# A change to a kernel

A Trainium2 kernel in Tile for eight cores. Each change is traced through the code before it is run; then its result is given, and at the end why.

## The inputs

From the reference program:

~~~python
kernel_name = 'mk_recurrent_d1_jaxref_r8_5aaa19'
_drawn_inputs = setup_float32
def setup_float32(seed: int=0):
    np.random.seed(seed)
    _w = jnp.asarray
    def _L0_attn_setup():
        import jax, jax.numpy as jnp
        import numpy as np
        KEY_DIM = 128
        SCALE = KEY_DIM ** (-0.5)
        key = jax.random.key(0)
        k1, k2, k3, k4 = jax.random.split(key, 4)
        B, S, E = (4, 256, 128)
        x = jax.random.normal(k1, (B, S, E), dtype=jnp.float32)
        WQ = jax.random.normal(k2, (KEY_DIM, E), dtype=jnp.float32) * E ** (-0.5)
        WK = jax.random.normal(k3, (KEY_DIM, E), dtype=jnp.float32) * E ** (-0.5)
        WV = jax.random.normal(k4, (KEY_DIM, E), dtype=jnp.float32) * E ** (-0.5)
        return {'x': x, 'WQ': WQ, 'WK': WK, 'WV': WV}
    _L0_attn_in = _L0_attn_setup()
    def _L0_ffn_setup():
        import jax, jax.numpy as jnp
        import numpy as np
        EPS = 1e-06
        N_EXPERTS = 8
        def _rms_norm(x, scale, eps=EPS):
            mean_sq = jnp.mean(x.astype(jnp.float32) ** 2, axis=-1, keepdims=True)
            s = scale.astype(jnp.float32) * jax.lax.rsqrt(mean_sq + eps)
            return x * s.astype(x.dtype)
        def _dist2(x, y):
            nx = jnp.sum(x ** 2, axis=-1)[..., :, None]
            ny = jnp.sum(y ** 2, axis=-1)[..., None, :]
            return nx + ny - 2.0 * (x @ y.T)
        key = jax.random.key(0)
        ks = jax.random.split(key, 5)
        dim, hidden, E = (128, 256, N_EXPERTS)
        x = jax.random.normal(ks[0], (4, 256, dim), dtype=jnp.float32)
        scale = jnp.ones((dim,), dtype=jnp.float32)
        centroids = jax.random.normal(ks[1], (E, dim), dtype=jnp.float32)
        up_w = jax.random.normal(ks[2], (E, dim, hidden * 2), dtype=jnp.float32) * dim ** (-0.5)
        down_w = jax.random.normal(ks[3], (E, hidden, dim), dtype=jnp.float32) * hidden ** (-0.5)
        return {'x': x, 'scale': scale, 'centroids': centroids, 'up_w': up_w, 'down_w': down_w}
    _L0_ffn_in = _L0_ffn_setup()
    _d = {'L0_attn_x': _L0_attn_in['x'], 'L0_attn_WQ': _L0_attn_in['WQ'], 'L0_attn_WK': _L0_attn_in['WK'], 'L0_attn_WV': _L0_attn_in['WV'], 'L0_ffn_scale': _L0_ffn_in['scale'], 'L0_ffn_centroids': _L0_ffn_in['centroids'], 'L0_ffn_up_w': _L0_ffn_in['up_w'], 'L0_ffn_down_w': _L0_ffn_in['down_w']}
    _x0 = _d['L0_attn_x']
    _d['L0_attn_x'] = jax.random.normal(jax.random.fold_in(jax.random.key(0), 1), (4, 512, 128), dtype=_x0.dtype)
    del _x0
    return _d
def setup_float32(seed=0):
    import zlib
    import numpy as np
    out = dict(_drawn_inputs(seed))
    spreads = {'L0_ffn_scale': (1.0, 0.2)}
    factors = {}
    for name, (base, spread) in spreads.items():
        noise = np.random.default_rng([zlib.crc32(name.encode()), seed]).standard_normal(out[name].shape)
        drawn = base * np.exp(spread * noise) if base else spread * noise
        out[name] = jnp.asarray(drawn.astype(out[name].dtype))
    for name, factor in factors.items():
        out[name] = (out[name] * factor).astype(out[name].dtype)
    return out
def setup_inputs():
    return {k: jnp.asarray(v).astype(jnp.bfloat16) for k, v in setup_float32(0).items()}
~~~

## The kernel

This version passes the check below.

~~~python
from contextlib import ExitStack
import concourse.bass as bass
import concourse.tile as tile
from concourse import mybir
from concourse.libnrt import PhysicalAddress
from concourse.replica_groups import get_dma_mask_from_physical
BF = mybir.dt.bfloat16
F32 = mybir.dt.float32
ALU = mybir.AluOpType
ACT = mybir.ActivationFunctionType
AX = mybir.AxisListType
NEG = -1.0e30
SCALE = 128.0 ** -0.5
def input_shard_spec():
    return {"L0_attn_x": (("core_a", "core_b"), None, None)}
def kernel(tc, ins, outs):
    nc = tc.nc
    x, out = ins["L0_attn_x"], outs[0]
    wq, wk, wv = ins["L0_attn_WQ"], ins["L0_attn_WK"], ins["L0_attn_WV"]
    scale, cent = ins["L0_ffn_scale"], ins["L0_ffn_centroids"]
    up, down = ins["L0_ffn_up_w"], ins["L0_ffn_down_w"]
    mm = nc.tensor.matmul
    dve, act, gp, pe = nc.vector, nc.scalar, nc.gpsimd, nc.tensor
    with ExitStack() as es:
        pool = es.enter_context(tc.sbuf_pool(name="sb", bufs=1))
        ps = es.enter_context(tc.psum_pool(name="ps", bufs=1))
        def sb(shape, dt, name):
            return pool.tile(shape, dt, name=name)
        def bank(tag, name, dt=F32):
            return ps.tile([128, 512 if dt == F32 else 1024], dt, name=name, tag=tag)
        def fl(ap):
            return ap.rearrange("p a b -> p (a b)")
        every = [sb([128, 8, 128], BF, f"every{i}") for i in range(2)]
        res = [sb([128, 128], BF, f"res{i}") for i in range(2)]
        with tc.manual_schedule():
            x_sb = sb([128, 4, 128], BF, "x_sb")
            cent_sb = sb([128, 128], BF, "cent_sb")
            sc_d = sb([128, 1], BF, "sc_d")
            wqk = sb([128, 2, 128], BF, "wqk")
            wv_sb = sb([128, 128], BF, "wv_sb")
            up_sb = sb([128, 8, 512], BF, "up_sb")
            dn_sb = sb([128, 8, 2, 128], BF, "dn_sb")
            one = sb([128, 128], BF, "one")
            dve.memset(one[:], 1.0)
            dve.memset(cent_sb[:], 0.0)
            nc.sync.dma_start(out=x_sb[:].rearrange("p (h q) e -> p h (q e)", q=2), in_=x.rearrange("b (h p q) e -> p (b h) (q e)", p=128, q=2))
            act.preload_act_table_set("natural_log_exp_and_others")
            act.dma_start(out=sc_d[:], in_=scale.rearrange("(d o) -> d o", o=1))
            nc.sync.dma_start(out=cent_sb[0:8, :], in_=cent[:, :])
            act.dma_start(out=wqk[:, 0, :], in_=wq[:, :])
            nc.sync.dma_start(out=wqk[:, 1, :], in_=wk[:, :])
            nc.sync.dma_start(out=up_sb[:, 0:4], in_=up[0:4].rearrange("e d h -> d e h"))
            nc.sync.dma_start(out=wv_sb[:], in_=wv[:, :])
            nc.sync.dma_start(out=up_sb[:, 4:8], in_=up[4:8].rearrange("e d h -> d e h"))
            nc.sync.dma_start(out=dn_sb[:], in_=down.rearrange("e (p k) d -> p e k d", k=2))
            zero = sb([128, 128], BF, "zero")
            dve.memset(zero[:], 0.0)
            cneg = sb([128, 128], BF, "cneg")
            dve.memset(cneg[:], -1.0 / 128)
            hneg = sb([128, 128], BF, "hneg")
            dve.memset(hneg[:], -0.5)
            eps = sb([128, 1], F32, "eps")
            dve.memset(eps[:], 1e-11)
            mhalf = sb([128, 2], F32, "mhalf")
            dve.memset(mhalf[:], -0.5)
            vpar = dve.partition_id() % 2
            ident = sb([128, 128], BF, "ident")
            gp.affine_select(out=ident[:], in_=one[:], pattern=[[1, 128]], compare_op=ALU.is_equal, fill=0.0, base=0, channel_multiplier=-1)
            mS = sb([128, 3, 128], BF, "mS")
            for k, op in ((0, ALU.is_gt), (1, ALU.is_ge)):
                gp.affine_select(out=mS[:, k], in_=zero[:], pattern=[[-1, 128]], compare_op=op, fill=NEG, base=0, channel_multiplier=1)
            cmat = sb([128, 128], BF, "cmat")
            gp.affine_select(out=cmat[:], in_=cneg[:], pattern=[[1, 128]], compare_op=ALU.not_equal, fill=1.0 - 1.0 / 128, base=0, channel_multiplier=-1)
            ident2 = sb([128, 128], BF, "ident2")
            gp.tensor_scalar(ident2[:], ident[:], 2.0, None, ALU.mult)
            scf = sb([128, 1], F32, "scf")
            gp.tensor_copy(scf[:], sc_d[:])
            own = lambda i: bass.ds(vpar + 2 * i, 1)
            xv = x_sb[:].rearrange("p (i q) d -> p i q d", q=2)
            warm_t = bank("P2", "warm")
            def warm(n, w=512, wt=None):
                for _ in range(n):
                    mm((wt or warm_t)[:, 0:w].rearrange("p (a b) -> p a b", b=128), lhsT=one[:], rhs=one[:].rearrange("p (a b) -> p a b", a=1).broadcast_to([128, w // 128, 128]), start=True, stop=True)
            warm(4)
            S = [bank(f"S{i}", f"S{i}") for i in range(2)]
            def prefill(i, q):
                c = 256 * i + 128 * q
                mm(S[i][:, c:c + 128], lhsT=ident[:], rhs=mS[:, 1 + q, :], start=(q == 0), stop=False, skip_group_check=True)
            xl = sb([128, 4, 128], BF, "xl")
            st = sb([128, 4, 6], F32, "st")
            mv = sb([128, 4, 2], F32, "mv")
            chl = sb([128, 2, 8], BF, "chl")
            ct = sb([128, 8], BF, "ct")
            sq = sb([128, 8], F32, "sq")
            shl = sb([128, 2, 8], BF, "shl")
            xoT = sb([128, 2, 128], BF, "xoT")
            cT = sb([128, 2, 8], BF, "cT")
            lnv = sb([128, 2], F32, "lnv")
            rr = sb([128, 2], F32, "rr")
            rp = sb([128, 2], F32, "rp")
            ve = sb([128, 4], F32, "ve")
            rs = sb([128, 4], F32, "rs")
            w2 = sb([128, 2, 8], F32, "w2")
            lg = sb([128, 2, 8], F32, "lg")
            lmax = sb([128, 2, 1], F32, "lmax")
            oh = sb([128, 2, 8], BF, "oh")
            xr = sb([128, 2, 128], BF, "xr")
            xn = sb([128, 4, 128], BF, "xn")
            xrT = sb([128, 2, 128], BF, "xrT")
            xnT = sb([128, 4, 128], BF, "xnT")
            wvT = sb([128, 128], BF, "wvT")
            A = sb([128, 128], BF, "A")
            M = sb([128, 2, 8, 128], BF, "M")
            xre = sb([128, 2, 8, 128], BF, "xre")
            zT = sb([128, 256], BF, "zT")
            nm = sb([128, 2], F32, "nm")
            def rstd(e, j0):
                gp.tensor_scalar(ve[:, j0:j0 + 2], mv[:, j0:j0 + 2, 1], 1e-5, None, ALU.add)
                gp.tensor_tensor(rs[:, j0:j0 + 2], ve[:, j0:j0 + 2], mhalf[:], ALU.pow)
            def rms(eng, i):
                eng.tensor_scalar(xr[:, i], xl[:, i], mv[:, i, 0:1], rr[:, i:i + 1], ALU.subtract, ALU.mult)
            dve.tensor_copy(mS[:, 2], mS[:, bass.ds(vpar, 1), :])
            dve.bn_stats(out=st[:, 0], in_=x_sb[:, own(0), :])
            dve.bn_stats(out=st[:, 1], in_=x_sb[:, own(1), :])
            dve.bn_aggr(out=mv[:, 0], in_=st[:, 0])
            dve.tensor_copy(xl[:, 0:2].rearrange("p i (q d) -> p i q d", q=1), xv[:, :, bass.ds(vpar, 1), :])
            prefill(0, 0)
            prefill(0, 1)
            warm(1, 512)
            p_c = bank("P0", "p_c", BF)
            pe.transpose(p_c[:, 0:8], cent_sb[:], ident[:, 0:8])
            p_c2 = bank("P4", "p_c2", BF)
            pe.transpose(p_c2[:, 0:8], cent_sb[:], ident[:, 0:8])
            act.activation(shl[:, 0], p_c2[:, 0:8], ACT.Square)
            act.copy(ct[:], p_c2[:, 0:8])
            dve.tensor_tensor(chl[:, 0], p_c[:, 0:8], sc_d[:].broadcast_to([128, 8]), ALU.mult)
            dve.bn_aggr(out=mv[:, 1], in_=st[:, 1])
            dve.scalar_tensor_tensor(chl[:, 1], p_c[:, 0:8], scf[:], chl[:, 0], ALU.mult, ALU.subtract)
            dve.tensor_tensor(sq[:], ct[:], ct[:], ALU.mult)
            dve.tensor_copy(xl[:, 2:4].rearrange("p i (q d) -> p i q d", q=1), xv[:, :, bass.ds(vpar * -1 + 1, 1), :])
            dve.tensor_tensor(shl[:, 1], sq[:], shl[:, 0], ALU.subtract)
            rstd(gp, 0)
            act.activation(lnv[:], mv[:, 0:2, 1], ACT.Ln, bias=eps[:], scale=1.0 + 1e-6)
            act.activation(rp[:], lnv[:], ACT.Exp, scale=0.5)
            warm(1, 384)
            p_x = bank("P1", "p_x", BF)
            for i in range(2):
                pe.transpose(p_x[:, 128 * i:128 * i + 128], xl[:, i], ident[:])
            p_m = bank("P5", "p_m")
            p_n = bank("P3", "p_n")
            for k in range(2):
                mm(p_m[:, 0:8], lhsT=cmat[:], rhs=chl[:, k], start=(k == 0), stop=(k == 1))
            prefill(1, 0)
            for k in range(2):
                mm(p_n[:, 0:8], lhsT=hneg[:], rhs=shl[:, k], start=(k == 0), stop=(k == 1))
            prefill(1, 1)
            warm(1, 128)
            p_a = bank("P4", "p_a")
            mm(p_a[:, 0:128], lhsT=wqk[:, 0], rhs=wqk[:, 1], start=True, stop=True)
            act.copy(fl(xoT[:]), p_x[:, 0:256])
            dve.tensor_copy(cT[:, 0], p_m[:, 0:8])
            dve.reciprocal(rr[:], rp[:])
            dve.tensor_tensor(cT[:, 1], p_m[:, 0:8], cT[:, 0], ALU.subtract)
            rms(dve, 0)
            dve.bn_stats(out=st[:, 2], in_=xl[:, 2])
            rms(gp, 1)
            p_l = bank("P5", "p_l")
            for i in range(2):
                for k in range(2):
                    mm(p_l[:, 8 * i:8 * i + 8], lhsT=xoT[:, i], rhs=cT[:, k], start=(k == 0), stop=(k == 1))
            warm(1, 128)
            for i in range(2):
                act.activation(w2[:, i], p_n[:, 0:8], ACT.Copy, scale=rp[:, i:i + 1])
            act.copy(A[:], p_a[:, 0:128])
            act.preload_act_table_set("exp_and_others")
            dve.tensor_tensor(lg[:], p_l[:, 0:16].rearrange("p (i e) -> p i e", i=2), w2[:], ALU.add)
            warm2 = bank("P0", "warm2")
            tiles = {"p_r": bank("P1", "p_r", BF), "S0": S[0], "S1": S[1]}
            warm(1, 128, warm2)
            pe.transpose(tiles["p_r"][:, 0:128], xr[:, 0], ident[:])
            warm(4, 128, warm2)
            def pt(name, dt=F32):
                if name not in tiles:
                    tiles[name] = bank(tags[name], name, dt)
                return tiles[name]
            tg = sb([128, 2, 2, 128], F32, "tg")
            ug = sb([128, 2, 2, 128], F32, "ug")
            ac = sb([128, 2, 2, 128], BF, "ac")
            ae = sb([128, 2, 2, 8, 128], BF, "ae")
            gf = sb([128, 2, 128], BF, "gf")
            o_sb = sb([128, 2, 128], BF, "o_sb")
            rsum = sb([128, 2], F32, "rsum")
            rinv = sb([128, 2], F32, "rinv")
            pr = sb([128, 2, 4, 128], BF, "pr")
            pT = sb([128, 2, 4, 128], BF, "pT")
            uT = sb([128, 2, 128], BF, "uT")
            engines = {"A": act, "D": dve, "G": gp, "P": pe}
            def copy(eng, dst, src, scale=None):
                if eng is act:
                    act.activation(dst, src, ACT.Copy, scale=1.0 if scale is None else scale)
                elif scale is None:
                    eng.tensor_copy(dst, src)
                else:
                    eng.tensor_scalar(dst, src, scale, None, ALU.mult)
            def bn(e, j):
                dve.bn_stats(out=st[:, j], in_=xl[:, j])
            def agg(e, j):
                dve.bn_aggr(out=mv[:, j], in_=st[:, j])
            def gate_max(e):
                dve.tensor_reduce(lmax[:, :, 0], lg[:], AX.X, ALU.max)
            def one_hot(e):
                dve.tensor_tensor(oh[:], lg[:], lmax[:].broadcast_to([128, 2, 8]), ALU.is_ge)
            def norm(e, j):
                e.tensor_scalar(xn[:, j], xl[:, j], mv[:, j, 0:1], rs[:, j:j + 1], ALU.subtract, ALU.mult)
            def norm_t(e, j):
                pe.transpose(pt("p_xo" if j < 2 else "p_xt", BF)[:, 128 * (j % 2):128 * (j % 2) + 128], xn[:, j], ident[:])
            def norm_tc(e, h):
                copy(e, xnT[:, h:4:2], pt("p_xt" if h else "p_xo")[:, 0:256].rearrange("p (j t) -> p j t", j=2))
            def rms_t(e, i):
                pe.transpose(pt("p_r")[:, 128 * i:128 * i + 128], xr[:, i], ident[:])
            def rms_tc(e, i):
                copy(e, xrT[:, i], pt("p_r")[:, 128 * i:128 * i + 128], scf[:])
            def mask(e, i, e0):
                for k in range(4):
                    pe.transpose(pt(f"pm{i}{e0}", BF)[:, 128 * k:128 * k + 128], oh[:, i, e0 + k:e0 + k + 1].broadcast_to([128, 128]), ident[:])
            def mask_c(e, i, e0):
                copy(e, fl(M[:, i, e0:e0 + 4]), pt(f"pm{i}{e0}")[:, 0:512])
            def masked_in(e, i, e0, n, psum=False):
                s_ = slice(e0, e0 + n)
                m = pt(f"pm{i}0")[:, 128 * e0:128 * (e0 + n)].rearrange("p (e t) -> p e t", e=n) if psum else M[:, i, s_]
                dve.tensor_tensor(xre[:, i, s_], xrT[:, i:i + 1].broadcast_to([128, n, 128]), m, ALU.mult)
            def up_proj(e, i, k, e0, n):
                h = pt(f"h{i}{k}")
                for x_ in range(e0, e0 + n):
                    for v in (1, 0):
                        mm(h[:, 128 * v:128 * v + 128], lhsT=up_sb[:, x_, 256 * v + k:256 * v + 256:2], rhs=xre[:, i, x_], start=(x_ == 0 and v == 1), stop=(x_ == 7), skip_group_check=True)
            def tanh_g(e, i, k):
                act.activation(tg[:, i, k], pt(f"h{i}{k}")[:, 128:256], ACT.Tanh, scale=0.5)
            def gate(e, i, k):
                dve.scalar_tensor_tensor(ug[:, i, k], tg[:, i, k], 1.0, pt(f"h{i}{k}")[:, 128:256], ALU.add, ALU.mult)
            def gated(e, i, k):
                dve.tensor_tensor(ac[:, i, k], ug[:, i, k], pt(f"h{i}{k}")[:, 0:128], ALU.mult)
            def masked_act(e, i, k, e0, n):
                e.tensor_tensor(ae[:, i, k, e0:e0 + n], ac[:, i, k:k + 1].broadcast_to([128, n, 128]), M[:, i, e0:e0 + n], ALU.mult)
            def skip_add(e, i):
                mm(pt(f"py{i}")[:, 0:128], lhsT=ident2[:], rhs=xn[:, i], start=True, stop=False, skip_group_check=True)
            left = [16, 16]
            def down_proj(e, i, k, e0, n):
                for x_ in range(e0, e0 + n):
                    left[i] -= 1
                    mm(pt(f"py{i}")[:, 0:128], lhsT=ae[:, i, k, x_], rhs=dn_sb[:, x_, k], start=False, stop=(left[i] == 0), skip_group_check=True)
            nk = (256, 512)
            def query(e):
                mm(pt("p_z")[:, 0:256].rearrange("p (i t) -> p i t", i=2), lhsT=A[:], rhs=xnT[:, 0:4:2], start=True, stop=True)
            def query_c(e):
                copy(e, zT[:], pt("p_z")[:, 0:256], SCALE)
            def scores(e, i):
                mm(S[i][:, 0:nk[i]], lhsT=zT[:, 128 * i:128 * i + 128], rhs=fl(xnT[:])[:, 0:nk[i]], start=False, stop=True, skip_group_check=True)
            def row_max(e, i):
                dve.tensor_reduce(nm[:, i:i + 1], S[i][:, 0:nk[i]], AX.X, ALU.max, negate=True)
            def softmax_exp(e, i):
                act.activation(fl(pr[:, i])[:, 0:nk[i]], S[i][:, 0:nk[i]], ACT.Exp, bias=nm[:, i:i + 1], accum_out=rsum[:, i:i + 1])
            def recip(e, i):
                dve.reciprocal(rinv[:, i:i + 1], rsum[:, i:i + 1])
            def prob_t(e, i):
                for j in range(2 * i + 2):
                    pe.transpose(pt(f"pp{i}", BF)[:, 128 * j:128 * j + 128], pr[:, i, j], ident[:])
            def prob_tc(e, i):
                copy(e, fl(pT[:, i])[:, 0:nk[i]], pt(f"pp{i}")[:, 0:nk[i]])
            def mix(e, i):
                for j in range(2 * i + 2):
                    mm(pt(f"pu{i}")[:, 0:128], lhsT=xn[:, (0, 2, 1, 3)[j]], rhs=pT[:, i, j], start=(j == 0), stop=(j == 2 * i + 1))
            def mix_c(e, i):
                copy(e, uT[:, i], pt(f"pu{i}")[:, 0:128])
            def value_t(e):
                pe.transpose(pt("p_wv", BF)[:, 0:128], wv_sb[:], ident[:])
            def value_tc(e):
                copy(e, wvT[:], pt("p_wv")[:, 0:128])
            def attend(e, i):
                mm(pt(f"po{i}")[:, 0:128], lhsT=uT[:, i], rhs=wvT[:], start=True, stop=True)
            def attend_c(e, i):
                copy(e, o_sb[:, i], pt(f"po{i}")[:, 0:128], rinv[:, i:i + 1])
            def silu(e, i):
                act.activation(gf[:, i], pt(f"py{i}")[:, 0:128], ACT.Silu, scale=0.5)
            def gate_out(e, i):
                dve.tensor_tensor(gf[:, i], gf[:, i], o_sb[:, i], ALU.mult)
            def add_x(e, i):
                dve.tensor_tensor(res[i][:], gf[:, i], xl[:, i], ALU.add)
            tags = dict(item.split(":") for item in """
                pm00:P0 pm04:P5 pm10:P4 pm14:P3 h01:P2 h00:P1 p_xo:P5 p_wv:P4 p_xt:P3 p_z:P5 h11:P4 py0:P3 py1:P2 h10:P5
                pp0:S0 pp1:S1 pu0:S0 po0:P4 pu1:S1 po1:S1
            """.split())
            order = """
                gate_max()D one_hot()D mask(0,0)P bn(3)D rms_tc(0)D mask(0,4)P agg(2)D rms_t(1)P agg(3)D mask(1,0)P mask(1,4)P
                mask_c(0,4)A masked_in(0,0,2,1)D up_proj(0,1,0,2)P norm(1)G mask_c(1,0)A rstd(2)G rms_tc(1)D mask_c(1,4)A
                norm(2)G masked_in(0,2,2,1)D up_proj(0,0,0,2)P norm(0)D masked_in(0,4,4)D norm_t(1)P up_proj(0,1,2,2)P
                norm(3)D norm_t(0)P up_proj(0,0,2,2)P mask_c(0,0)D value_t()P norm_tc(0)A up_proj(0,1,4,4)P masked_in(1,0,4)D
                value_tc()D norm_t(2)P tanh_g(0,1)A gate(0,1)D masked_in(1,4,4)D norm_t(3)P query()P up_proj(0,0,4,4)P
                query_c()A up_proj(1,1,0,4)P norm_tc(1)A gated(0,1)D scores(0)P skip_add(0)P scores(1)P masked_act(0,1,4,2)G
                tanh_g(0,0)A up_proj(1,1,4,4)P gate(0,0)D row_max(0)D softmax_exp(0)A row_max(1)D tanh_g(1,1)A softmax_exp(1)A
                gated(0,0)D skip_add(1)P up_proj(1,0,0,4)P prob_t(0)P up_proj(1,0,4,4)P gate(1,1)D recip(0)D
                masked_act(0,1,6,2)G prob_t(1)P prob_tc(0)A masked_act(0,1,0,4)D mix(0)P gated(1,1)D tanh_g(1,0)A
                masked_act(0,0,4,2)G masked_act(0,0,6,2)G masked_act(0,0,0,4)D mix_c(0)A down_proj(0,1,4,2)P
                down_proj(0,0,4,2)P down_proj(0,1,6,2)P recip(1)D down_proj(0,0,6,2)P silu_table()A attend(0)P
                masked_act(1,1,6,2)G gate(1,0)D down_proj(0,1,0,4)P prob_tc(1)D masked_act(1,1,4,2)G gated(1,0)D mix(1)P
                masked_act(1,1,0,4)D masked_act(1,0,0,4)D down_proj(0,0,0,4)P down_proj(1,1,0,4)P attend_c(0)D
                down_proj(1,1,6,2)P down_proj(1,0,0,4)P down_proj(1,1,4,2)P mix_c(1)A attend(1)P masked_act(1,0,6,2)D
                masked_act(1,0,4,2)G down_proj(1,0,6,2)P down_proj(1,0,4,2)P silu(0)A attend_c(1)A silu(1)A gate_out(0)D
                add_x(0)D gate_out(1)D add_x(1)D
            """
            def silu_table(e):
                act.preload_act_table(ACT.Silu)
            steps = {f.__name__: f for f in (rstd, silu_table, bn, agg, gate_max, one_hot, norm, norm_t, norm_tc, rms_t, rms_tc, mask, mask_c, masked_in, up_proj, tanh_g, gate, gated, masked_act, skip_add, down_proj, query, query_c, scores, row_max, softmax_exp, recip, prob_t, prob_tc, mix, mix_c, value_t, value_tc, attend, attend_c, silu, gate_out, add_x)}
            for item in order.split():
                name, rest = item.split("(")
                args, eng = rest.split(")")
                steps[name](engines[eng], *[int(a) for a in args.split(",") if a])
        ov = out.rearrange("b (i p q) e -> i p b (q e)", p=128, i=2)
        with tc.collective(replica_groups=[list(range(8))], shared_outs=[t[:] for t in every], sems=2) as cc:
            for arm in tc.SwitchCoreId([mybir.EngineType.Pool, mybir.EngineType.SP], n=128):
                lgc = arm.logical
                base = lgc - lgc % 8
                r = lgc % 8
                k = int(arm)
                chip = range(k - k % 8, k - k % 8 + 8)
                dst = [q for q in chip if PhysicalAddress.from_phys(q).to_logical() == base][0]
                pa = PhysicalAddress.from_phys(dst)
                mask = get_dma_mask_from_physical(k, dst)
                n = sum(bin(get_dma_mask_from_physical(q, dst)).count("1") for q in chip)
                for i in range(2):
                    cc.remote_dma(every[i][:, r, :], res[i][:], remote_sem=cc.sems[i], pid=pa.pnc, routing_id=pa.rid, dma_engine_mask=mask)
                if r == 0:
                    for i in range(2):
                        cc.wait_inc(cc.sems[i], n, acquire=[every[i][:]])
                        nc.sync.dma_start(out=ov[i], in_=every[i][:].rearrange("p (b q) e -> p b (q e)", b=4))
~~~

## The check

Each version is built for the chip and then run in the instruction-level simulator with its race detector on. The run must end, and the outputs must be finite and agree with the reference within bounds. A version can fail by a data race, a semaphore race, a deadlock, NaN or inf, wrong values, a read of memory that it has not written, or a refusal by the build. The simulator fills memory that was never written with NaN and refuses most reads of bytes that still belong to an earlier tile. Tile gives a tile its slot at its first write; tiles of one tag take their slots in the order in which the code first writes them, while other ready work may be reordered; a deadlock over slots is found when the kernel is built.

## Change 1, to the kernel above

~~~diff
--- before.py
+++ after.py
@@ -40,8 +40,10 @@
             wv_sb = sb([128, 128], BF, "wv_sb")
             up_sb = sb([128, 8, 512], BF, "up_sb")
             dn_sb = sb([128, 8, 2, 128], BF, "dn_sb")
-            one = sb([128, 128], BF, "one")
-            dve.memset(one[:], 1.0)
+            ones = sb([128, 512], BF, "ones")
+            dve.memset(ones[:, 0:128], 1.0)
+            dve.memset(ones[:, 128:512], 1.0)
+            one = ones[:, 0:128]
             dve.memset(cent_sb[:], 0.0)
             nc.sync.dma_start(out=x_sb[:].rearrange("p (h q) e -> p h (q e)", q=2), in_=x.rearrange("b (h p q) e -> p (b h) (q e)", p=128, q=2))
             act.preload_act_table_set("natural_log_exp_and_others")
@@ -49,14 +51,14 @@
             nc.sync.dma_start(out=cent_sb[0:8, :], in_=cent[:, :])
             act.dma_start(out=wqk[:, 0, :], in_=wq[:, :])
             nc.sync.dma_start(out=wqk[:, 1, :], in_=wk[:, :])
+            nc.sync.dma_start(out=wv_sb[:], in_=wv[:, :])
             nc.sync.dma_start(out=up_sb[:, 0:4], in_=up[0:4].rearrange("e d h -> d e h"))
-            nc.sync.dma_start(out=wv_sb[:], in_=wv[:, :])
             nc.sync.dma_start(out=up_sb[:, 4:8], in_=up[4:8].rearrange("e d h -> d e h"))
             nc.sync.dma_start(out=dn_sb[:], in_=down.rearrange("e (p k) d -> p e k d", k=2))
             zero = sb([128, 128], BF, "zero")
             dve.memset(zero[:], 0.0)
-            cneg = sb([128, 128], BF, "cneg")
-            dve.memset(cneg[:], -1.0 / 128)
+            mone = sb([128, 128], BF, "mone")
+            dve.memset(mone[:], -1.0)
             hneg = sb([128, 128], BF, "hneg")
             dve.memset(hneg[:], -0.5)
             eps = sb([128, 1], F32, "eps")
@@ -69,38 +71,41 @@
             mS = sb([128, 3, 128], BF, "mS")
             for k, op in ((0, ALU.is_gt), (1, ALU.is_ge)):
                 gp.affine_select(out=mS[:, k], in_=zero[:], pattern=[[-1, 128]], compare_op=op, fill=NEG, base=0, channel_multiplier=1)
-            cmat = sb([128, 128], BF, "cmat")
-            gp.affine_select(out=cmat[:], in_=cneg[:], pattern=[[1, 128]], compare_op=ALU.not_equal, fill=1.0 - 1.0 / 128, base=0, channel_multiplier=-1)
             ident2 = sb([128, 128], BF, "ident2")
             gp.tensor_scalar(ident2[:], ident[:], 2.0, None, ALU.mult)
             scf = sb([128, 1], F32, "scf")
             gp.tensor_copy(scf[:], sc_d[:])
             own = lambda i: bass.ds(vpar + 2 * i, 1)
             xv = x_sb[:].rearrange("p (i q) d -> p i q d", q=2)
-            warm_t = bank("P2", "warm")
-            def warm(n, w=512, wt=None):
+            fill_t = bank("P5", "fill")
+            def warm(n, w=512):
                 for _ in range(n):
-                    mm((wt or warm_t)[:, 0:w].rearrange("p (a b) -> p a b", b=128), lhsT=one[:], rhs=one[:].rearrange("p (a b) -> p a b", a=1).broadcast_to([128, w // 128, 128]), start=True, stop=True)
+                    mm(fill_t[:, 0:w], lhsT=one[:], rhs=ones[:, 0:w], start=True, stop=True)
             warm(4)
             S = [bank(f"S{i}", f"S{i}") for i in range(2)]
             def prefill(i, q):
                 c = 256 * i + 128 * q
                 mm(S[i][:, c:c + 128], lhsT=ident[:], rhs=mS[:, 1 + q, :], start=(q == 0), stop=False, skip_group_check=True)
+            dve.tensor_copy(mS[:, 2], mS[:, bass.ds(vpar, 1), :])
+            for i in range(2):
+                prefill(i, 0)
+                prefill(i, 1)
             xl = sb([128, 4, 128], BF, "xl")
             st = sb([128, 4, 6], F32, "st")
             mv = sb([128, 4, 2], F32, "mv")
             chl = sb([128, 2, 8], BF, "chl")
-            ct = sb([128, 8], BF, "ct")
+            c2 = sb([128, 8], F32, "c2")
             sq = sb([128, 8], F32, "sq")
             shl = sb([128, 2, 8], BF, "shl")
             xoT = sb([128, 2, 128], BF, "xoT")
-            cT = sb([128, 2, 8], BF, "cT")
             lnv = sb([128, 2], F32, "lnv")
             rr = sb([128, 2], F32, "rr")
-            rp = sb([128, 2], F32, "rp")
+            nbx = sb([128, 2], F32, "nbx")
             ve = sb([128, 4], F32, "ve")
             rs = sb([128, 4], F32, "rs")
-            w2 = sb([128, 2, 8], F32, "w2")
+            nb = sb([128, 4], F32, "nb")
+            w2 = sb([128, 2, 2, 8], F32, "w2")
+            uw = sb([128, 2, 8], F32, "uw")
             lg = sb([128, 2, 8], F32, "lg")
             lmax = sb([128, 2, 1], F32, "lmax")
             oh = sb([128, 2, 8], BF, "oh")
@@ -110,75 +115,11 @@
             xnT = sb([128, 4, 128], BF, "xnT")
             wvT = sb([128, 128], BF, "wvT")
             A = sb([128, 128], BF, "A")
-            M = sb([128, 2, 8, 128], BF, "M")
+            M = sb([128, 2, 4, 128], BF, "M")
             xre = sb([128, 2, 8, 128], BF, "xre")
             zT = sb([128, 256], BF, "zT")
             nm = sb([128, 2], F32, "nm")
-            def rstd(e, j0):
-                gp.tensor_scalar(ve[:, j0:j0 + 2], mv[:, j0:j0 + 2, 1], 1e-5, None, ALU.add)
-                gp.tensor_tensor(rs[:, j0:j0 + 2], ve[:, j0:j0 + 2], mhalf[:], ALU.pow)
-            def rms(eng, i):
-                eng.tensor_scalar(xr[:, i], xl[:, i], mv[:, i, 0:1], rr[:, i:i + 1], ALU.subtract, ALU.mult)
-            dve.tensor_copy(mS[:, 2], mS[:, bass.ds(vpar, 1), :])
-            dve.bn_stats(out=st[:, 0], in_=x_sb[:, own(0), :])
-            dve.bn_stats(out=st[:, 1], in_=x_sb[:, own(1), :])
-            dve.bn_aggr(out=mv[:, 0], in_=st[:, 0])
-            dve.tensor_copy(xl[:, 0:2].rearrange("p i (q d) -> p i q d", q=1), xv[:, :, bass.ds(vpar, 1), :])
-            prefill(0, 0)
-            prefill(0, 1)
-            warm(1, 512)
-            p_c = bank("P0", "p_c", BF)
-            pe.transpose(p_c[:, 0:8], cent_sb[:], ident[:, 0:8])
-            p_c2 = bank("P4", "p_c2", BF)
-            pe.transpose(p_c2[:, 0:8], cent_sb[:], ident[:, 0:8])
-            act.activation(shl[:, 0], p_c2[:, 0:8], ACT.Square)
-            act.copy(ct[:], p_c2[:, 0:8])
-            dve.tensor_tensor(chl[:, 0], p_c[:, 0:8], sc_d[:].broadcast_to([128, 8]), ALU.mult)
-            dve.bn_aggr(out=mv[:, 1], in_=st[:, 1])
-            dve.scalar_tensor_tensor(chl[:, 1], p_c[:, 0:8], scf[:], chl[:, 0], ALU.mult, ALU.subtract)
-            dve.tensor_tensor(sq[:], ct[:], ct[:], ALU.mult)
-            dve.tensor_copy(xl[:, 2:4].rearrange("p i (q d) -> p i q d", q=1), xv[:, :, bass.ds(vpar * -1 + 1, 1), :])
-            dve.tensor_tensor(shl[:, 1], sq[:], shl[:, 0], ALU.subtract)
-            rstd(gp, 0)
-            act.activation(lnv[:], mv[:, 0:2, 1], ACT.Ln, bias=eps[:], scale=1.0 + 1e-6)
-            act.activation(rp[:], lnv[:], ACT.Exp, scale=0.5)
-            warm(1, 384)
-            p_x = bank("P1", "p_x", BF)
-            for i in range(2):
-                pe.transpose(p_x[:, 128 * i:128 * i + 128], xl[:, i], ident[:])
-            p_m = bank("P5", "p_m")
-            p_n = bank("P3", "p_n")
-            for k in range(2):
-                mm(p_m[:, 0:8], lhsT=cmat[:], rhs=chl[:, k], start=(k == 0), stop=(k == 1))
-            prefill(1, 0)
-            for k in range(2):
-                mm(p_n[:, 0:8], lhsT=hneg[:], rhs=shl[:, k], start=(k == 0), stop=(k == 1))
-            prefill(1, 1)
-            warm(1, 128)
-            p_a = bank("P4", "p_a")
-            mm(p_a[:, 0:128], lhsT=wqk[:, 0], rhs=wqk[:, 1], start=True, stop=True)
-            act.copy(fl(xoT[:]), p_x[:, 0:256])
-            dve.tensor_copy(cT[:, 0], p_m[:, 0:8])
-            dve.reciprocal(rr[:], rp[:])
-            dve.tensor_tensor(cT[:, 1], p_m[:, 0:8], cT[:, 0], ALU.subtract)
-            rms(dve, 0)
-            dve.bn_stats(out=st[:, 2], in_=xl[:, 2])
-            rms(gp, 1)
-            p_l = bank("P5", "p_l")
-            for i in range(2):
-                for k in range(2):
-                    mm(p_l[:, 8 * i:8 * i + 8], lhsT=xoT[:, i], rhs=cT[:, k], start=(k == 0), stop=(k == 1))
-            warm(1, 128)
-            for i in range(2):
-                act.activation(w2[:, i], p_n[:, 0:8], ACT.Copy, scale=rp[:, i:i + 1])
-            act.copy(A[:], p_a[:, 0:128])
-            act.preload_act_table_set("exp_and_others")
-            dve.tensor_tensor(lg[:], p_l[:, 0:16].rearrange("p (i e) -> p i e", i=2), w2[:], ALU.add)
-            warm2 = bank("P0", "warm2")
-            tiles = {"p_r": bank("P1", "p_r", BF), "S0": S[0], "S1": S[1]}
-            warm(1, 128, warm2)
-            pe.transpose(tiles["p_r"][:, 0:128], xr[:, 0], ident[:])
-            warm(4, 128, warm2)
+            tiles = {"S0": S[0], "S1": S[1]}
             def pt(name, dt=F32):
                 if name not in tiles:
                     tiles[name] = bank(tags[name], name, dt)
@@ -203,32 +144,95 @@
                 else:
                     eng.tensor_scalar(dst, src, scale, None, ALU.mult)
             def bn(e, j):
-                dve.bn_stats(out=st[:, j], in_=xl[:, j])
+                dve.bn_stats(out=st[:, j], in_=x_sb[:, own(j), :] if j < 2 else xl[:, j])
             def agg(e, j):
                 dve.bn_aggr(out=mv[:, j], in_=st[:, j])
+            def take(e, h):
+                dve.tensor_copy(xl[:, 2 * h:2 * h + 2].rearrange("p i (q d) -> p i q d", q=1), xv[:, :, bass.ds(vpar * -1 + 1 if h else vpar, 1), :])
+            def var_eps(e, h):
+                gp.tensor_scalar(ve[:, 2 * h:2 * h + 2], mv[:, 2 * h:2 * h + 2, 1], 1e-5, None, ALU.add)
+            def var_pow(e, h):
+                gp.tensor_tensor(rs[:, 2 * h:2 * h + 2], ve[:, 2 * h:2 * h + 2], mhalf[:], ALU.pow)
+            def rms_ln(e):
+                act.activation(lnv[:], mv[:, 0:2, 1], ACT.Ln, bias=eps[:], scale=1.0 + 1e-6)
+            def rms_exp(e):
+                act.activation(mv[:, 0:2, 1], lnv[:], ACT.Exp, scale=0.5)
+            def rms_inv(e):
+                if e is act:
+                    act.activation(rr[:], lnv[:], ACT.Exp, scale=-0.5)
+                else:
+                    dve.reciprocal(rr[:], mv[:, 0:2, 1])
+            def exp_table(e):
+                act.preload_act_table_set("exp_and_others")
+            def rms_bias(e):
+                dve.scalar_tensor_tensor(nbx[:], mv[:, 0:2, 0], -1.0, rr[:], ALU.mult, ALU.mult)
+            def norm_bias(e, h):
+                dve.scalar_tensor_tensor(nb[:, 2 * h:2 * h + 2], mv[:, 2 * h:2 * h + 2, 0], -1.0, rs[:, 2 * h:2 * h + 2], ALU.mult, ALU.mult)
+            def standardize(e, dst, j, r, b):
+                if e is act:
+                    act.activation(dst, xl[:, j], ACT.Identity, bias=b, scale=r)
+                else:
+                    e.tensor_scalar(dst, xl[:, j], mv[:, j, 0:1], r, ALU.subtract, ALU.mult)
+            def rms(e, i):
+                standardize(e, xr[:, i], i, rr[:, i:i + 1], nbx[:, i:i + 1])
+            def norm(e, j):
+                standardize(e, xn[:, j], j, rs[:, j:j + 1], nb[:, j:j + 1])
+            first = set()
+            def mm_part(tile, c, lhsT, rhs):
+                mm(pt(tile)[:, c:c + 8], lhsT=lhsT, rhs=rhs, start=tile not in first, stop=True, skip_group_check=True)
+                first.add(tile)
+            def cent_t(e, k):
+                pe.transpose(pt("p_c2" if k else "p_c", BF)[:, 0:8], cent_sb[:], ident[:, 0:8])
+            def cent_hi(e):
+                dve.tensor_tensor(chl[:, 0], pt("p_c")[:, 0:8], sc_d[:].broadcast_to([128, 8]), ALU.mult)
+            def cent_full(e):
+                dve.tensor_tensor(c2[:], pt("p_c")[:, 0:8], sc_d[:].broadcast_to([128, 8]), ALU.mult)
+            def cent_lo(e):
+                dve.tensor_tensor(chl[:, 1], c2[:], chl[:, 0], ALU.subtract)
+            def sq_hi(e):
+                act.activation(shl[:, 0], pt("p_c2")[:, 0:8], ACT.Square)
+            def sq_full(e):
+                act.activation(sq[:], pt("p_c2")[:, 0:8], ACT.Square)
+            def sq_lo(e):
+                e.tensor_tensor(shl[:, 1], sq[:], shl[:, 0], ALU.subtract)
+            def sum_mm(e, k):
+                mm_part("p_n", 0, mone[:], chl[:, k])
+            def norm_mm(e, k):
+                mm_part("p_n", 8, hneg[:], shl[:, k])
+            def x_t(e, i):
+                pe.transpose(pt("p_x", BF)[:, 128 * i:128 * i + 128], xl[:, i], ident[:])
+            def x_tc(e):
+                copy(e, fl(xoT[:]), pt("p_x")[:, 0:256])
+            def logit_mm(e, k):
+                for i in range(2):
+                    mm_part("p_l", 8 * i, xoT[:, i], chl[:, k])
+            def offsets(e):
+                dve.tensor_tensor(w2[:], pt("p_n")[:, 0:16].rearrange("p (o s e) -> p o s e", o=1, s=2).broadcast_to([128, 2, 2, 8]), mv[:, 0:2].rearrange("p i (s o) -> p i s o", o=1).broadcast_to([128, 2, 2, 8]), ALU.mult)
+            def offset(e):
+                dve.tensor_tensor(uw[:], w2[:, :, 0], w2[:, :, 1], ALU.add)
+            def logits(e):
+                dve.tensor_tensor(lg[:], pt("p_l")[:, 0:16].rearrange("p (i e) -> p i e", i=2), uw[:], ALU.add)
             def gate_max(e):
                 dve.tensor_reduce(lmax[:, :, 0], lg[:], AX.X, ALU.max)
             def one_hot(e):
                 dve.tensor_tensor(oh[:], lg[:], lmax[:].broadcast_to([128, 2, 8]), ALU.is_ge)
-            def norm(e, j):
-                e.tensor_scalar(xn[:, j], xl[:, j], mv[:, j, 0:1], rs[:, j:j + 1], ALU.subtract, ALU.mult)
             def norm_t(e, j):
                 pe.transpose(pt("p_xo" if j < 2 else "p_xt", BF)[:, 128 * (j % 2):128 * (j % 2) + 128], xn[:, j], ident[:])
             def norm_tc(e, h):
                 copy(e, xnT[:, h:4:2], pt("p_xt" if h else "p_xo")[:, 0:256].rearrange("p (j t) -> p j t", j=2))
             def rms_t(e, i):
-                pe.transpose(pt("p_r")[:, 128 * i:128 * i + 128], xr[:, i], ident[:])
+                pe.transpose(pt("p_r", BF)[:, 128 * i:128 * i + 128], xr[:, i], ident[:])
             def rms_tc(e, i):
                 copy(e, xrT[:, i], pt("p_r")[:, 128 * i:128 * i + 128], scf[:])
             def mask(e, i, e0):
-                for k in range(4):
-                    pe.transpose(pt(f"pm{i}{e0}", BF)[:, 128 * k:128 * k + 128], oh[:, i, e0 + k:e0 + k + 1].broadcast_to([128, 128]), ident[:])
-            def mask_c(e, i, e0):
-                copy(e, fl(M[:, i, e0:e0 + 4]), pt(f"pm{i}{e0}")[:, 0:512])
-            def masked_in(e, i, e0, n, psum=False):
-                s_ = slice(e0, e0 + n)
-                m = pt(f"pm{i}0")[:, 128 * e0:128 * (e0 + n)].rearrange("p (e t) -> p e t", e=n) if psum else M[:, i, s_]
-                dve.tensor_tensor(xre[:, i, s_], xrT[:, i:i + 1].broadcast_to([128, n, 128]), m, ALU.mult)
+                for x_ in range(e0, e0 + 4):
+                    pe.transpose(pt(f"pm{i}", BF)[:, 128 * x_:128 * x_ + 128], oh[:, i, x_:x_ + 1].broadcast_to([128, 128]), ident[:])
+            def mask_ps(i, e0, n):
+                return pt(f"pm{i}")[:, 128 * e0:128 * (e0 + n)].rearrange("p (e t) -> p e t", e=n)
+            def mask_c(e, i):
+                copy(e, fl(M[:, i]), pt(f"pm{i}")[:, 512:1024])
+            def masked_in(e, i, e0, n):
+                dve.tensor_tensor(xre[:, i, e0:e0 + n], xrT[:, i:i + 1].broadcast_to([128, n, 128]), mask_ps(i, e0, n), ALU.mult)
             def up_proj(e, i, k, e0, n):
                 h = pt(f"h{i}{k}")
                 for x_ in range(e0, e0 + n):
@@ -241,7 +245,7 @@
             def gated(e, i, k):
                 dve.tensor_tensor(ac[:, i, k], ug[:, i, k], pt(f"h{i}{k}")[:, 0:128], ALU.mult)
             def masked_act(e, i, k, e0, n):
-                e.tensor_tensor(ae[:, i, k, e0:e0 + n], ac[:, i, k:k + 1].broadcast_to([128, n, 128]), M[:, i, e0:e0 + n], ALU.mult)
+                e.tensor_tensor(ae[:, i, k, e0:e0 + n], ac[:, i, k:k + 1].broadcast_to([128, n, 128]), M[:, i, e0 - 4:e0 - 4 + n] if e0 >= 4 else mask_ps(i, e0, n), ALU.mult)
             def skip_add(e, i):
                 mm(pt(f"py{i}")[:, 0:128], lhsT=ident2[:], rhs=xn[:, i], start=True, stop=False, skip_group_check=True)
             left = [16, 16]
@@ -249,6 +253,12 @@
                 for x_ in range(e0, e0 + n):
                     left[i] -= 1
                     mm(pt(f"py{i}")[:, 0:128], lhsT=ae[:, i, k, x_], rhs=dn_sb[:, x_, k], start=False, stop=(left[i] == 0), skip_group_check=True)
+            def fill(e, w):
+                warm(1, w)
+            def qk(e):
+                mm(pt("p_a")[:, 0:128], lhsT=wqk[:, 0], rhs=wqk[:, 1], start=True, stop=True)
+            def qk_c(e):
+                copy(e, A[:], pt("p_a")[:, 0:128])
             nk = (256, 512)
             def query(e):
                 mm(pt("p_z")[:, 0:256].rearrange("p (i t) -> p i t", i=2), lhsT=A[:], rhs=xnT[:, 0:4:2], start=True, stop=True)
@@ -287,30 +297,34 @@
             def add_x(e, i):
                 dve.tensor_tensor(res[i][:], gf[:, i], xl[:, i], ALU.add)
             tags = dict(item.split(":") for item in """
-                pm00:P0 pm04:P5 pm10:P4 pm14:P3 h01:P2 h00:P1 p_xo:P5 p_wv:P4 p_xt:P3 p_z:P5 h11:P4 py0:P3 py1:P2 h10:P5
-                pp0:S0 pp1:S1 pu0:S0 po0:P4 pu1:S1 po1:S1
+                p_c2:P0 p_c:P1 p_x:P2 p_n:P3 p_a:P1 p_wv:P0 p_l:P4 p_r:P1 p_xo:P4 py0:P5 pm0:P3 pm1:P0 p_z:P4 h01:P2 h00:P4
+                p_xt:P1 h10:P1 pp0:S0 h11:P2 pu0:S0 py1:P1 pp1:S1 po0:P3 pu1:S1 po1:P2
             """.split())
             order = """
-                gate_max()D one_hot()D mask(0,0)P bn(3)D rms_tc(0)D mask(0,4)P agg(2)D rms_t(1)P agg(3)D mask(1,0)P mask(1,4)P
-                mask_c(0,4)A masked_in(0,0,2,1)D up_proj(0,1,0,2)P norm(1)G mask_c(1,0)A rstd(2)G rms_tc(1)D mask_c(1,4)A
-                norm(2)G masked_in(0,2,2,1)D up_proj(0,0,0,2)P norm(0)D masked_in(0,4,4)D norm_t(1)P up_proj(0,1,2,2)P
-                norm(3)D norm_t(0)P up_proj(0,0,2,2)P mask_c(0,0)D value_t()P norm_tc(0)A up_proj(0,1,4,4)P masked_in(1,0,4)D
-                value_tc()D norm_t(2)P tanh_g(0,1)A gate(0,1)D masked_in(1,4,4)D norm_t(3)P query()P up_proj(0,0,4,4)P
-                query_c()A up_proj(1,1,0,4)P norm_tc(1)A gated(0,1)D scores(0)P skip_add(0)P scores(1)P masked_act(0,1,4,2)G
-                tanh_g(0,0)A up_proj(1,1,4,4)P gate(0,0)D row_max(0)D softmax_exp(0)A row_max(1)D tanh_g(1,1)A softmax_exp(1)A
-                gated(0,0)D skip_add(1)P up_proj(1,0,0,4)P prob_t(0)P up_proj(1,0,4,4)P gate(1,1)D recip(0)D
-                masked_act(0,1,6,2)G prob_t(1)P prob_tc(0)A masked_act(0,1,0,4)D mix(0)P gated(1,1)D tanh_g(1,0)A
-                masked_act(0,0,4,2)G masked_act(0,0,6,2)G masked_act(0,0,0,4)D mix_c(0)A down_proj(0,1,4,2)P
-                down_proj(0,0,4,2)P down_proj(0,1,6,2)P recip(1)D down_proj(0,0,6,2)P silu_table()A attend(0)P
-                masked_act(1,1,6,2)G gate(1,0)D down_proj(0,1,0,4)P prob_tc(1)D masked_act(1,1,4,2)G gated(1,0)D mix(1)P
-                masked_act(1,1,0,4)D masked_act(1,0,0,4)D down_proj(0,0,0,4)P down_proj(1,1,0,4)P attend_c(0)D
-                down_proj(1,1,6,2)P down_proj(1,0,0,4)P down_proj(1,1,4,2)P mix_c(1)A attend(1)P masked_act(1,0,6,2)D
-                masked_act(1,0,4,2)G down_proj(1,0,6,2)P down_proj(1,0,4,2)P silu(0)A attend_c(1)A silu(1)A gate_out(0)D
-                add_x(0)D gate_out(1)D add_x(1)D
+                bn(1)D bn(0)D fill(224)P cent_t(1)P take(0)D cent_t(0)P agg(1)D agg(0)D sq_hi()A fill(224)P x_t(1)P cent_hi()D
+                cent_full()D var_eps(0)G sq_full()A take(1)D cent_lo()D x_t(0)P sq_lo()D rms_ln()A rms_exp()A norm_mm(0)P
+                var_pow(0)G sum_mm(0)P x_tc()A bn(2)D fill(352)P norm_mm(1)P bn(3)D sum_mm(1)P offsets()D qk()P rms_inv()A
+                qk_c()A fill(32)P value_t()P rms(1)G agg(3)D rms_bias()D rms(0)A logit_mm(0)P logit_mm(1)P offset()D
+                norm_bias(0)D logits()D agg(2)D norm(1)A fill(512)P fill(32)P rms_t(0)P gate_max()D norm_t(1)P norm(0)A
+                norm_t(0)P one_hot()D var_eps(1)G var_pow(1)G skip_add(0)P value_tc()D rms_tc(0)D exp_table()A mask(0,0)P
+                mask(1,4)P rms_t(1)P norm_tc(0)D mask(1,0)P norm(2)G masked_in(0,0,2)D query()P masked_in(0,2,2)D
+                norm_bias(1)D query_c()A norm(3)D up_proj(0,1,0,2)P rms_tc(1)D mask(0,4)P up_proj(0,1,2,2)P up_proj(0,0,0,2)P
+                norm_t(3)P masked_in(0,4,4)D norm_t(2)P mask_c(1)A up_proj(0,0,2,2)P norm_tc(1)A up_proj(0,1,4,4)P
+                tanh_g(0,1)A mask_c(0)D scores(0)P masked_in(1,4,4)D masked_in(1,0,4)D row_max(0)D up_proj(0,0,4,4)P
+                gate(0,1)D gated(0,1)D tanh_g(0,0)A gate(0,0)D softmax_exp(0)A scores(1)P row_max(1)D up_proj(1,0,0,4)P
+                up_proj(1,0,4,4)P tanh_g(1,0)A masked_act(0,1,6,2)G masked_act(0,1,4,2)G prob_t(0)P up_proj(1,1,0,4)P
+                prob_tc(0)A recip(0)D up_proj(1,1,4,4)P gated(0,0)D softmax_exp(1)A tanh_g(1,1)A gate(1,0)D
+                masked_act(0,0,4,2)D mix(0)P gated(1,0)D mix_c(0)A masked_act(0,0,0,4)D skip_add(1)P down_proj(0,1,4,2)P
+                prob_t(1)P recip(1)D masked_act(0,1,0,4)D down_proj(0,1,6,2)P masked_act(0,0,6,2)G gate(1,1)D prob_tc(1)D
+                down_proj(0,0,4,2)P gated(1,1)D masked_act(1,0,4,2)G masked_act(1,0,0,4)D down_proj(0,0,6,2)P silu_table()A
+                down_proj(1,0,4,2)P attend(0)P down_proj(0,1,0,4)P masked_act(1,1,6,2)D masked_act(1,1,0,4)D mix(1)P mix_c(1)A
+                masked_act(1,0,6,2)G down_proj(1,0,6,2)P down_proj(0,0,0,4)P attend_c(0)A down_proj(1,1,6,2)P attend(1)P
+                silu(0)A masked_act(1,1,4,2)G down_proj(1,1,4,2)P gate_out(0)D down_proj(1,1,0,4)P add_x(0)D attend_c(1)A
+                down_proj(1,0,0,4)P silu(1)A gate_out(1)D add_x(1)D
             """
             def silu_table(e):
                 act.preload_act_table(ACT.Silu)
-            steps = {f.__name__: f for f in (rstd, silu_table, bn, agg, gate_max, one_hot, norm, norm_t, norm_tc, rms_t, rms_tc, mask, mask_c, masked_in, up_proj, tanh_g, gate, gated, masked_act, skip_add, down_proj, query, query_c, scores, row_max, softmax_exp, recip, prob_t, prob_tc, mix, mix_c, value_t, value_tc, attend, attend_c, silu, gate_out, add_x)}
+            steps = {f.__name__: f for f in (bn, agg, take, var_eps, var_pow, rms_ln, rms_exp, rms_inv, exp_table, rms_bias, norm_bias, standardize, rms, norm, cent_t, cent_hi, cent_full, cent_lo, sq_hi, sq_full, sq_lo, sum_mm, norm_mm, x_t, x_tc, logit_mm, offsets, offset, logits, gate_max, one_hot, norm_t, norm_tc, rms_t, rms_tc, mask, mask_c, masked_in, up_proj, tanh_g, gate, gated, masked_act, skip_add, down_proj, fill, qk, qk_c, query, query_c, scores, row_max, softmax_exp, recip, prob_t, prob_tc, mix, mix_c, value_t, value_tc, attend, attend_c, silu, gate_out, add_x, silu_table)}
             for item in order.split():
                 name, rest = item.split("(")
                 args, eng = rest.split(")")
~~~

### Trace

1. The diff, hunk by hunk.
 - `one` becomes a view of `ones` [128,512], filled by two memsets. The `wv_sb` load moves ahead of `up_sb[:, 0:4]`. `cneg` becomes `mone` (-1.0).
 - `cmat` goes. `warm` writes `fill_t` (tag P5) with `rhs=ones[:, 0:w]`. All four `prefill` calls move up.
 - `ct`, `cT` and `rp` go. `c2`, `nbx`, `nb` and `uw` come, `w2` becomes [128,2,2,8], and `M` shrinks to four experts per `i`.
 - The straight-line head becomes steps (`take`, `cent_*`, `sq_*`, `rms_*`, `sum_mm`, `norm_mm`, `logit_mm`, `offsets` and others).
 - One bf16 bank `pm{i}` holds eight masks. `masked_act` reads experts 0-3 from PSUM, experts 4-7 from `M`.
 - `tags`, `order` and `steps` are rewritten.

2. Constants and fills. `warm` reads `ones[:, 0:w]` with w of 512, 224, 352 or 32. Both memsets cover 0:512 first. `one[:]` slices an access pattern, as `fl(pr[:, i])[:, ...]` also does. `fill_t` is 512 fp32, one bank. The last `fill(32)` precedes `skip_add(0)`, which opens `py0` on P5, so no fill follows a change of owner.

3. Prefill. `dve.tensor_copy(mS[:, 2], ...)` now precedes the four matmuls that read `mS[:, 1+q]`. In each bank q=0 has start and q=1 writes other columns with clear bits. `scores(1)` over 0:512 overwrites 0:256 and adds on 256:512, as needed. `scores(0)` adds on 0:256.

4. Logit algebra. The target is (x-mean)·cs - 0.5|c|²·std. `sum_mm` puts -sum(cs) in `p_n[0:8]`, and `norm_mm` puts -0.5|c|² in `p_n[8:16]`. `offsets` multiplies slot s by `mv[:, i, s]`: the mean for s=0 and, for s=1, what `rms_exp` wrote over the variance, `Exp(0.5*lnv)` = std. `offset` adds the two, and `logits` adds x·cs. The algebra agrees. The hi/lo pairs `chl` and `shl` keep the second bf16 part, taken from the fp32 `c2` and `sq`, so precision is kept.

5. Does overwriting `mv[:, 0:2, 1]` spoil another reader? `var_eps(0)G` and `rms_ln` read the variance, and both stand before `rms_exp` in the order; Tile tracks the write after read. Later `rms_bias`, `norm_bias` and `standardize` take only `mv[..., 0]`. It closes.

6. Accumulation flags in `mm_part`. `p_n`: `norm_mm(0)` starts and clears the bank's bits. `sum_mm(0)` lands on clear bits in 0:8 and overwrites. `norm_mm(1)` and `sum_mm(1)` add. `p_l`: k=0 gives i=0 with start and i=1 overwriting; k=1 adds both. The Trainium skill's PSUM page names this idiom: only the first matmul in the bank carries first_mm, and groups use disjoint columns. `stop=True` each time has no effect on hardware there, and `skip_group_check=True` is set.

7. Slots, tag by tag, each new owner against the last read of the old.
 - P0: `p_c2` ends at `sq_full`; `p_wv` ends at `value_tc()D`; then `mask(1,4)` opens `pm1`, two places later than `value_tc` and `rms_tc(0)`.
 - P1: `p_c` ends at `cent_full`; `p_a` at `qk_c`; `p_r` at `rms_tc(1)`, before `norm_t(3)` opens `p_xt`; that ends at `norm_tc(1)`, before `up_proj(1,0,0,4)`; `h10` ends at `gated(1,0)D`, before `skip_add(1)`.
 - P2: `p_x` ends at `x_tc`; `h01` at `gated(0,1)`, before `up_proj(1,1,0,4)`; `h11` at `gated(1,1)`, before `attend(1)`.
 - P3: `p_n` ends at `offsets`; `pm0` is last read by `masked_act(0,1,0,4)D`, before `attend(0)`.
 - P4: `p_l` ends at `logits`; `p_xo` at `norm_tc(0)`; `p_z` at `query_c()A`, before `up_proj(0,0,0,2)`.
 - S0 and S1: softmax_exp, prob_t, prob_tc, mix, mix_c follow in turn.
 Eight tags, eight banks. Every wait points backwards in the written order, so no cycle over slots appears.

8. Masks. `mask(1,4)` writes `pm1` columns 512:1024 and `mask(1,0)` 0:512; 1024 bf16 is 2 KiB. `mask_c` copies 512:1024 to `M[:, i]`, and `masked_act` indexes `e0 - 4`. Does a GpSimd call reach PSUM? The G calls are (0,1,6), (0,1,4), (0,0,6), (1,0,4), (1,0,6), (1,1,4): all have e0 of at least 4, so they read `M`. The e0=0 calls are all D with one PSUM input. `mask(0,4)` writes the bank that `masked_in(0,2,2)` reads; Tile serialises a bank between two engines.

9. Expert coverage. `masked_in` covers 0-7 for both i before the matching `up_proj`. Each h bank starts at x_=0, v=1. `down_proj` for i=0: 2+2+2+2+4+4 = 16; for i=1: 2+2+2+2+4+4 = 16. Each follows its own `masked_act`. For instance `masked_act(1,1,4,2)G` stands directly before `down_proj(1,1,4,2)`. `silu(0)` follows `down_proj(0,0,0,4)`, and `silu(1)` follows the last one.

10. ScalarE tables. Ln, Exp, Square and Identity run before `exp_table`. Tanh and softmax Exp come after it, and the last of them, `tanh_g(1,1)`, precedes `silu_table`. Copies after that are filler functions. `rms_inv()A` is Exp(-0.5·lnv), the right reciprocal root. `norm(1)A` and `norm(0)A` follow `norm_bias(0)D`; `rms(0)A` follows `rms_bias()D`.

11. Engine legality: `sq_lo()A` calls `e.tensor_tensor(shl[:, 1], sq[:], shl[:, 0], ALU.subtract)` with `e = act`. Is a two-tensor op allowed on ScalarE? The Trainium skill's ScalarE page names activations, constant add or multiply and copy; it neither lists nor forbids this one. Operands are SBUF, [128,8], starting at partition 0. No printed line decides it outright. It stays the main risk.

12. Remaining operands. `offsets` takes one PSUM and one SBUF input, both viewed as [128,2,2,8]. `rearrange` with o=1 gives the broadcast axis on each. All names in `order` are in `steps`, and each `pt(..., BF)` comes before the plain `pt` of the same tile. SBUF use falls: `M` loses 2 KiB per partition and `ones` adds 768 bytes.

13. Weighing. No unordered access, slot cycle, unwritten read or wrong sum was found. The riskiest new memory access is `masked_act` reading `pm0` from PSUM late, closed by `attend(0)P` standing after `masked_act(0,1,0,4)D`. The one open point is `tensor_tensor` on ScalarE, which would be a build refusal if absent. The forecast is a pass.

Verdict before the run: it passes the check (chance of passing: 76 in 100).

### Result

The version passed the check.

## Why change 1 passed

A near version read memory that it had not written, or went out of bounds:

~~~text
concourse.bass_interp.WorkerFailure: Worker process crashed during simulation: 1 (exit code 1), 2 (exit code 1), 3 (exit code 1), 4 (exit code 1), 5 (exit code 1), 6 (exit code 1), 7 (exit code 1), 8 (exit code 1)
Worker 1 raised RuntimeError: Attempt to read data for sbuf tensor mS_141 (id: 24) accessed memory that's uninitialized
(The other workers' errors are in this exception's `raised`, and on stderr.)
~~~

From that version to this one (the hunks that bear on the fault; one other is left out):

~~~diff
--- before.py
+++ after.py
@@ -87,4 +87,5 @@
                 c = 256 * i + 128 * q
                 mm(S[i][:, c:c + 128], lhsT=ident[:], rhs=mS[:, 1 + q, :], start=(q == 0), stop=False, skip_group_check=True)
+            dve.tensor_copy(mS[:, 2], mS[:, bass.ds(vpar, 1), :])
             for i in range(2):
                 prefill(i, 0)
~~~

The riskiest point is the move of the mask prefill. `prefill` reads `mS[:, 1 + q, :]`, so q=1 reads `mS[:, 2]`, which only `dve.tensor_copy(mS[:, 2], mS[:, bass.ds(vpar, 1), :])` writes; the two `affine_select` calls fill `mS[:, 0]` and `mS[:, 1]`. Change 1 brings all four prefills forward, and the copy is placed just before their loop, so Tile sees the write first and makes TensorE wait for it.

The near version lacks the copy at that place, and the message reports a read of uninitialized bytes of `mS_141`. In the order of the code, the first read of the slice left unwritten is `prefill(0, 1)`; the message names only the tensor. The deciding rule: the simulator refuses an ordinary matmul's read of operand bytes never written. In the passing kernel before the change, the same copy stood before `prefill(0, 0)`.

The rest also holds: each new tag owner comes after the last read of the old one, every GpSimd `masked_act` has e0 of 4 or 6 and so reads `M` in SBUF, and both `down_proj` counts reach 16. One further hunk differs between the two versions and is not printed.

The trace in hindsight. The forecast was right. Step 3 decided it: it puts the copy into `mS[:, 2]` before the matmuls that read it, the very line the near version lacks.

Step 11 is false in its premise: the order has `sq_lo()D`, not `sq_lo()A`, so `e` is `dve` and the subtraction runs on VectorE. No step of the order puts a `tensor_tensor` on ScalarE, so the main risk of step 11 and the open point of step 13 do not exist, and the pass says nothing about that form. Step 7 also miscounts: `mask(1,4)` stands three places after `rms_tc(0)` and four after `value_tc()D`, not two; the order it argues from still holds. No run on a chip is shown.

Step 13 names `masked_act` on `pm0` as the riskiest access; the near run shows the `mS` read was the one that broke.

To carry over. When matmuls that read a mask are moved earlier in a traced kernel, check that every slice they read, including one filled by a separate copy, is written by a line above them.
